# Re-tiling the dropout, matmul and layernorm kernel to 126-row groups with two large slots, looped engine programs and a GpSimd relay of load completions

A Trainium2 kernel in raw Bass, reviewed for correctness before it was run.

## The reference

~~~python
import numpy as np
import jax
import jax.numpy as jnp
def _softmax(x, axis=-1):
    return jax.nn.softmax(x, axis=axis)
def _gelu(x):
    return jax.nn.gelu(x, approximate=True)
def _silu(x):
    return jax.nn.silu(x)
def _sigmoid(x):
    return jax.nn.sigmoid(x)
def _layernorm(x, axis=-1, eps=1e-05):
    m = jnp.mean(x, axis=axis, keepdims=True)
    v = jnp.var(x, axis=axis, keepdims=True)
    return (x - m) / jnp.sqrt(v + eps)
def _scatter_add(tgt, idx, src, axis=0):
    return tgt.at[idx].add(src)
def _segment_sum(src, seg, n):
    return jax.ops.segment_sum(src, seg, n)
kernel_name = 'mk_adj_resnorm_d1_adj_r2_853fbe'
def setup_inputs(seed: int=0):
    np.random.seed(seed)
    _w = jnp.asarray
    def _rec_inputs():
        import jax
        import jax.numpy as jnp
        _gk = jax.random.key(seed)
        x = -0.000929 + 1 * jax.random.normal(jax.random.fold_in(_gk, 1), (8192, 64), jnp.float32)
        _a = jax.random.bernoulli(jax.random.fold_in(_gk, 2), 0.00195312, (8192, 8192))
        _a = jnp.logical_or(_a, jnp.swapaxes(_a, -1, -2))
        _a = jnp.logical_or(_a, jnp.eye(8192, dtype=bool))
        _af = _a.astype(jnp.float32)
        _af = _af * jax.random.uniform(jax.random.fold_in(_gk, 3), (8192, 8192), jnp.float32, 0.05, 1)
        adj = _af
        return (x, adj)
    x, adj = _rec_inputs()
    def _L0_gnn_setup():
        import jax, jax.numpy as jnp
        import numpy as np
        P_DROP = 0.1
        key = jax.random.key(seed)
        k1, k2, k3 = jax.random.split(key, 3)
        N, D = (8192, 64)
        x = jax.random.normal(k1, (N, D), dtype=jnp.float32)
        adj = jax.random.uniform(k2, (N, N), dtype=jnp.float32)
        u = jax.random.uniform(k3, (N, D), dtype=jnp.float32)
        return {'x': x, 'adj': adj, 'u': u}
    _L0_gnn_all = _L0_gnn_setup()
    _L0_gnn_in = {k: v for k, v in _L0_gnn_all.items() if k in ('u',)}
    del _L0_gnn_all
    return {'x': x, 'adj': adj, 'L0_gnn_u': _L0_gnn_in['u']}
def reference(x, adj, L0_gnn_u):
    import jax
    import jax.numpy as jnp
    def _L0_gnn_ref(x, adj, u):
        import jax, jax.numpy as jnp
        import numpy as np
        P_DROP = 0.1
        keep = (u >= P_DROP).astype(x.dtype)
        x_drop = x * keep / (1.0 - P_DROP)
        return jnp.matmul(adj, x_drop)
    x = _layernorm(x + _L0_gnn_ref(x, adj, L0_gnn_u), axis=-1)
    return x
_drawn_inputs = setup_inputs
def setup_inputs(seed=0):
    import zlib
    import numpy as np
    out = dict(_drawn_inputs(seed))
    spreads = {}
    factors = {}
    for name, (base, spread) in spreads.items():
        noise = np.random.default_rng([zlib.crc32(name.encode()), seed]).standard_normal(out[name].shape)
        drawn = base * np.exp(spread * noise) if base else spread * noise
        out[name] = jnp.asarray(drawn.astype(out[name].dtype))
    for name, factor in factors.items():
        out[name] = (out[name] * factor).astype(out[name].dtype)
    return out
~~~

## The kernel before

This version passed the check below.

~~~python
from contextlib import ExitStack
from concourse import mybir
P = 128
N = 8192
D = 64
CHUNKS = N // P
TILES = 2
PAIRS = CHUNKS // TILES
DMA = 16
WIDTH = 512
GROUPS = WIDTH // P
BLOCKS = 15
SLOTS = 4
PER_PIECE = PAIRS // SLOTS
ROW = PER_PIECE * TILES * WIDTH
NEXT_WIDTH = 384
NEXT_GROUPS = NEXT_WIDTH // P
NEXT = [(0, 0, 0, 10), (1, 10, 10, 18), (2, 18, 18, 24), (3, 24, 24, 29), (2, 23, 29, 32)]
FINAL = [(0, 8), (8, 16), (16, 22), (22, 26), (26, 29), (29, 31), (31, 32)]
STORED = 2
STORE_GROUPS = STORED * GROUPS
P_DROP = 0.1
EPS = 1e-5
def dropout_matmul_layernorm(nc, x, u, adj, adj_next, adj_final, out):
    fp32 = mybir.dt.float32
    ALU = mybir.AluOpType
    x_dram = x.rearrange("(p c) d -> p (c d)", p=P)
    u_dram = u.rearrange("(p c) d -> p (c d)", p=P)
    out_dram = out.rearrange("(p c) d -> p (c d)", p=P)
    with ExitStack() as ctx:
        def sbuf(name, shape):
            return ctx.enter_context(nc.sbuf_tensor(name, shape, fp32))
        def psum(name, shape):
            return ctx.enter_context(nc.psum_tensor(name, shape, fp32))
        def semaphore(name):
            return ctx.enter_context(nc.semaphore(name))
        x_sb = sbuf("x_sb", [P, CHUNKS, D])
        dropped = sbuf("dropped", [P, CHUNKS, D])
        raw = sbuf("raw", [P, SLOTS, ROW])
        eye = sbuf("eye", [P, P])
        join = sbuf("join", [P, D])
        sums = sbuf("sums", [P, WIDTH])
        final_sums = sbuf("final_sums", [P, P])
        rows = sbuf("rows", [P, GROUPS, D])
        stats = sbuf("stats", [P, GROUPS, 6])
        moments = sbuf("moments", [P, GROUPS, 2])
        var_eps = sbuf("var_eps", [P, GROUPS])
        minus_half = sbuf("minus_half", [P, GROUPS])
        rstd = sbuf("rstd", [P, GROUPS])
        normed = sbuf("normed", [P, STORE_GROUPS, D])
        final_stats = sbuf("final_stats", [P, 6])
        final_moments = sbuf("final_moments", [P, 2])
        final_var = sbuf("final_var", [P, 1])
        final_rstd = sbuf("final_rstd", [P, 1])
        final_normed = sbuf("final_normed", [P, D])
        acc = psum("acc", [P, WIDTH])
        turned = psum("turned", [P, STORE_GROUPS, D])
        final_acc = psum("final_acc", [P, WIDTH])
        final_turned = psum("final_turned", [P, WIDTH])
        x_loaded = semaphore("x_loaded")
        u_loaded = semaphore("u_loaded")
        raw_loaded = [semaphore(f"raw_loaded{s}") for s in range(SLOTS)]
        next_loaded = [semaphore(f"next_loaded{n}") for n in range(len(NEXT))]
        final_loaded = [semaphore(f"final_loaded{n}") for n in range(len(FINAL))]
        drop_scaled = semaphore("drop_scaled")
        x_dropped = semaphore("x_dropped")
        squares_zeroed = semaphore("squares_zeroed")
        join_half = semaphore("join_half")
        eye_ready = semaphore("eye_ready")
        join_ready = semaphore("join_ready")
        minus_half_ready = semaphore("minus_half_ready")
        multiplied = semaphore("multiplied")
        final_multiplied = semaphore("final_multiplied")
        sums_ready = semaphore("sums_ready")
        final_sums_ready = semaphore("final_sums_ready")
        block_turned = semaphore("block_turned")
        final_turned_ready = semaphore("final_turned_ready")
        rows_ready = semaphore("rows_ready")
        stats_ready = semaphore("stats_ready")
        moments_ready = semaphore("moments_ready")
        var_ready = semaphore("var_ready")
        rstd_ready = semaphore("rstd_ready")
        normed_ready = semaphore("normed_ready")
        out_stored = semaphore("out_stored")
        next_stored = semaphore("next_stored")
        final_stored = semaphore("final_stored")
        block = ctx.enter_context(nc.Block())
        def out_groups(first, n):
            return out_dram[:, first * D:(first + n) * D]
        @block.sync
        def _(sp):
            sp.dma_start(dropped[:, :, :], u_dram).then_inc(u_loaded, DMA)
            sp.dma_start(x_sb[:, :, :], x_dram).then_inc(x_loaded, DMA)
            for s in range(SLOTS):
                sp.dma_start(raw[:, s, :], adj[s]).then_inc(raw_loaded[s], DMA)
            with sp.Fori(1, BLOCKS) as b:
                for s in range(SLOTS):
                    sp.wait_ge(multiplied, (b - 1) * SLOTS + s + 1)
                    sp.dma_start(raw[:, s, :], adj[b * SLOTS + s]).then_inc(raw_loaded[s], DMA)
            pair = TILES * NEXT_WIDTH
            for n, (s, q_slot, q0, q1) in enumerate(NEXT):
                sp.wait_ge(multiplied, (BLOCKS - 1) * SLOTS + s + 1)
                sp.dma_start(raw[:, s, (q0 - q_slot) * pair:(q1 - q_slot) * pair],
                             adj_next[:, q0 * pair:q1 * pair]).then_inc(next_loaded[n], DMA)
            sp.wait_ge(multiplied, BLOCKS * SLOTS + 1)
            pair = TILES * P
            for n, (q0, q1) in enumerate(FINAL):
                sp.dma_start(raw[:, 0, q0 * pair:q1 * pair],
                             adj_final[:, q0 * pair:q1 * pair]).then_inc(final_loaded[n], DMA)
            sp.wait_ge(normed_ready, BLOCKS + 1)
            stored = (BLOCKS - 1) * GROUPS
            sp.dma_start(out_groups(stored, GROUPS + NEXT_GROUPS),
                         normed[:, 0:GROUPS + NEXT_GROUPS, :]).then_inc(next_stored, DMA)
            sp.wait_ge(normed_ready, BLOCKS + 2)
            sp.dma_start(out_groups(CHUNKS - 1, 1), final_normed[:, :]).then_inc(final_stored, DMA)
            sp.wait_ge(next_stored, DMA)
            sp.wait_ge(final_stored, DMA)
        @block.tensor
        def _(pe):
            def multiply(sum_bank, width, s, q_slot, q0, q1):
                for q in range(q0, q1):
                    for t in range(TILES):
                        start = ((q - q_slot) * TILES + t) * width
                        last = nc.tensor.matmul(sum_bank[t * D:(t + 1) * D, 0:width], dropped[:, t * PAIRS + q, :],
                                                raw[:, s, start:start + width],
                                                start=(q == 0), stop=(q == PAIRS - 1))
                return last
            def turn(groups):
                for i in range(groups):
                    last = nc.tensor.matmul(turned[:, i, :], sums[:, i * P:(i + 1) * P], join[:, :],
                                            start=True, stop=True)
                last.then_inc(block_turned, 1)
            pe.wait_ge(x_dropped, 1)
            pe.wait_ge(eye_ready, 1)
            pe.wait_ge(join_ready, 1)
            nc.tensor.matmul(final_turned[:, 0:D], eye[:, :], x_sb[:, CHUNKS - 1, :], start=True, stop=False)
            with pe.Fori(0, BLOCKS) as b:
                for s in range(SLOTS):
                    pe.wait_ge(raw_loaded[s], (b + 1) * DMA)
                    first = s * PER_PIECE
                    multiply(acc, WIDTH, s, first, first, first + PER_PIECE).then_inc(multiplied, 1)
                pe.wait_ge(sums_ready, b + 1)
                turn(GROUPS)
            for n, (s, q_slot, q0, q1) in enumerate(NEXT):
                pe.wait_ge(next_loaded[n], DMA)
                multiply(acc, NEXT_WIDTH, s, q_slot, q0, q1).then_inc(multiplied, 1)
            for n, (q0, q1) in enumerate(FINAL):
                if n == 1:
                    pe.wait_ge(sums_ready, BLOCKS + 1)
                    turn(NEXT_GROUPS)
                pe.wait_ge(final_loaded[n], DMA)
                last = multiply(final_acc, P, 0, 0, q0, q1)
            last.then_inc(final_multiplied, 1)
            pe.wait_ge(final_sums_ready, 1)
            nc.tensor.matmul(final_turned[:, 0:D], final_sums[:, :], join[:, :],
                             start=False, stop=True).then_inc(final_turned_ready, 1)
        @block.scalar
        def _(act):
            def take_sums(b, done, width):
                act.wait_ge(multiplied, done)
                if b:
                    act.wait_ge(rows_ready, b)
                nc.scalar.copy(sums[:, 0:width], acc[:, 0:width]).then_inc(sums_ready, 1)
            for b in range(BLOCKS):
                take_sums(b, (b + 1) * SLOTS, WIDTH)
                if b % STORED == STORED - 1:
                    act.wait_ge(normed_ready, b + 1)
                    act.dma_start(out_groups((b + 1 - STORED) * GROUPS, STORE_GROUPS),
                                  normed[:, :, :]).then_inc(out_stored, DMA)
            take_sums(BLOCKS, BLOCKS * SLOTS + len(NEXT), NEXT_WIDTH)
            act.wait_ge(final_multiplied, 1)
            nc.scalar.copy(final_sums[:, :], final_acc[:, 0:P]).then_inc(final_sums_ready, 1)
            act.wait_ge(out_stored, BLOCKS // STORED * DMA)
        @block.vector
        def _(dve):
            dve.wait_ge(u_loaded, DMA)
            nc.vector.tensor_scalar(dropped[:, :, :], dropped[:, :, :], P_DROP, 1.0 / (1.0 - P_DROP),
                                    ALU.is_ge, ALU.mult).then_inc(drop_scaled, 1)
            dve.wait_ge(drop_scaled, 1)
            dve.wait_ge(x_loaded, DMA)
            nc.vector.tensor_tensor(dropped[:, :, :], dropped[:, :, :], x_sb[:, :, :],
                                    ALU.mult).then_inc(x_dropped, 1)
            def normalise(b, groups):
                if b:
                    dve.wait_ge(normed_ready, b)
                dve.wait_ge(block_turned, b + 1)
                nc.vector.tensor_tensor(rows[:, 0:groups, :], turned[:, 0:groups, :],
                                        x_sb[:, b * GROUPS:b * GROUPS + groups, :], ALU.add).then_inc(rows_ready, 1)
                dve.wait_ge(rows_ready, b + 1)
                for i in range(groups):
                    last = nc.vector.bn_stats(stats[:, i, :], rows[:, i, :])
                last.then_inc(stats_ready, 1)
                dve.wait_ge(stats_ready, b + 1)
                for i in range(groups):
                    last = nc.vector.bn_aggr(moments[:, i, :], stats[:, i, :])
                last.then_inc(moments_ready, 1)
                dve.wait_ge(moments_ready, b + 1)
                nc.vector.tensor_scalar(var_eps[:, 0:groups], moments[:, 0:groups, 1], EPS, None,
                                        ALU.add).then_inc(var_ready, 1)
                dve.wait_ge(rstd_ready, b + 1)
                if b >= STORED:
                    dve.wait_ge(out_stored, b // STORED * DMA)
                for i in range(groups):
                    last = nc.vector.tensor_scalar(normed[:, b % STORED * GROUPS + i, :], rows[:, i, :],
                                                   moments[:, i, 0:1], rstd[:, i:i + 1], ALU.subtract, ALU.mult)
                last.then_inc(normed_ready, 1)
            for b in range(BLOCKS):
                normalise(b, GROUPS)
            normalise(BLOCKS, NEXT_GROUPS)
            dve.wait_ge(final_turned_ready, 1)
            nc.vector.bn_stats(final_stats[:, :], final_turned[:, 0:D]).then_inc(stats_ready, 1)
            dve.wait_ge(stats_ready, BLOCKS + 2)
            nc.vector.bn_aggr(final_moments[:, :], final_stats[:, :]).then_inc(moments_ready, 1)
            dve.wait_ge(moments_ready, BLOCKS + 2)
            nc.vector.tensor_scalar(final_var[:, :], final_moments[:, 1:2], EPS, None, ALU.add).then_inc(var_ready, 1)
            dve.wait_ge(rstd_ready, BLOCKS + 2)
            nc.vector.tensor_scalar(final_normed[:, :], final_turned[:, 0:D], final_moments[:, 0:1],
                                    final_rstd[:, 0:1], ALU.subtract, ALU.mult).then_inc(normed_ready, 1)
        @block.gpsimd
        def _(pool):
            nc.gpsimd.memset(minus_half[:, :], -0.5).then_inc(minus_half_ready, 1)
            nc.gpsimd.memset(eye[:, :], 0.0).then_inc(squares_zeroed, 1)
            nc.gpsimd.memset(join[:, :], 0.0).then_inc(squares_zeroed, 1)
            pool.wait_ge(squares_zeroed, 2)
            nc.gpsimd.affine_select(out=eye[:, :], in_=eye[:, :], compare_op=ALU.not_equal, fill=1.0,
                                    base=0, pattern=[[-1, P]], channel_multiplier=1).then_inc(eye_ready, 1)
            nc.gpsimd.affine_select(out=join[:, :], in_=join[:, :], compare_op=ALU.not_equal, fill=1.0,
                                    base=0, pattern=[[-1, D]], channel_multiplier=1).then_inc(join_half, 1)
            pool.wait_ge(join_half, 1)
            nc.gpsimd.affine_select(out=join[:, :], in_=join[:, :], compare_op=ALU.not_equal, fill=1.0,
                                    base=-D, pattern=[[-1, D]], channel_multiplier=1).then_inc(join_ready, 1)
            pool.wait_ge(minus_half_ready, 1)
            for b in range(BLOCKS + 1):
                groups = GROUPS if b < BLOCKS else NEXT_GROUPS
                pool.wait_ge(var_ready, b + 1)
                nc.gpsimd.tensor_tensor(rstd[:, 0:groups], var_eps[:, 0:groups], minus_half[:, 0:groups],
                                        ALU.pow).then_inc(rstd_ready, 1)
            pool.wait_ge(var_ready, BLOCKS + 2)
            nc.gpsimd.tensor_tensor(final_rstd[:, :], final_var[:, :], minus_half[:, 0:1],
                                    ALU.pow).then_inc(rstd_ready, 1)
def kernel(x, adj, L0_gnn_u):
    import numpy as np
    import concourse.bacc as bacc
    from concourse.bass_utils import run_bass_kernel_spmd
    by_group = np.asarray(adj).reshape(P, CHUNKS, P, CHUNKS).transpose(1, 2, 3, 0)
    def by_pair(groups):
        return groups.reshape(-1, P, TILES, PAIRS, P).transpose(1, 3, 2, 0, 4)
    split = BLOCKS * GROUPS
    full = by_group[:split].reshape(BLOCKS, GROUPS, P, TILES, SLOTS, PER_PIECE, P).transpose(0, 4, 2, 5, 3, 1, 6)
    arrays = {
        "x_dram": np.ascontiguousarray(x),
        "u_dram": np.ascontiguousarray(L0_gnn_u),
        "adj_dram": np.ascontiguousarray(full).reshape(BLOCKS * SLOTS, P, ROW),
        "adj_next_dram": np.ascontiguousarray(by_pair(by_group[split:CHUNKS - 1])).reshape(P, CHUNKS * NEXT_WIDTH),
        "adj_final_dram": np.ascontiguousarray(by_pair(by_group[CHUNKS - 1:])).reshape(P, CHUNKS * P),
    }
    nc = bacc.Bacc("TRN2", target_bir_lowering=False, num_devices=1)
    fp32 = mybir.dt.float32
    args = [nc.dram_tensor(name, a.shape, fp32, kind="ExternalInput").ap() for name, a in arrays.items()]
    out = nc.dram_tensor("out_dram", (N, D), fp32, kind="ExternalOutput").ap()
    dropout_matmul_layernorm(nc, *args, out)
    got = run_bass_kernel_spmd(nc, [arrays], core_ids=[0])
    return got.results[0]["out_dram"]
~~~

## The change

The output rows are regrouped as 126 × 64 plus a final 128, so sixteen equal blocks of width 504 replace fifteen blocks and an odd remainder. Each half-block of `adj` then becomes one load of 64,512 contiguous bytes per partition. The ACT, DVE and Pool programs become hardware loops, with `turned_free` and `out_stored` primed so that the first trip needs no special case. Pool turns whole-slot and partial-slot load completions into one counter, `landed`, so that PE can run a single loop over all blocks while the last loads arrive in shrinking parts.

~~~diff
--- before.py
+++ after.py
@@ -1,120 +1,139 @@
 from contextlib import ExitStack
-from concourse import mybir
+from concourse import bass, mybir
 P = 128
 N = 8192
 D = 64
 CHUNKS = N // P
 TILES = 2
 PAIRS = CHUNKS // TILES
 DMA = 16
-WIDTH = 512
-GROUPS = WIDTH // P
-BLOCKS = 15
-SLOTS = 4
-PER_PIECE = PAIRS // SLOTS
-ROW = PER_PIECE * TILES * WIDTH
-NEXT_WIDTH = 384
-NEXT_GROUPS = NEXT_WIDTH // P
-NEXT = [(0, 0, 0, 10), (1, 10, 10, 18), (2, 18, 18, 24), (3, 24, 24, 29), (2, 23, 29, 32)]
+ROWS = 126
+GROUPS = 4
+WIDTH = GROUPS * ROWS
+BLOCKS = CHUNKS // GROUPS
+PAIR = TILES * WIDTH
+SLOT_PAIRS = [(0, 16), (16, 32)]
+SLOTS = len(SLOT_PAIRS)
+SLOT = max(q1 - q0 for q0, q1 in SLOT_PAIRS) * PAIR
+PARTS = [(0, 0, 6), (0, 6, 11), (0, 11, 16), (1, 16, 22), (1, 22, 26), (1, 26, 29), (1, 29, 31), (1, 31, 32)]
+IN_SLOT = [sum(part[0] == s for part in PARTS) for s in range(SLOTS)]
 FINAL = [(0, 8), (8, 16), (16, 22), (22, 26), (26, 29), (29, 31), (31, 32)]
 STORED = 2
 STORE_GROUPS = STORED * GROUPS
+STORES = BLOCKS // STORED
 P_DROP = 0.1
 EPS = 1e-5
-def dropout_matmul_layernorm(nc, x, u, adj, adj_next, adj_final, out):
+def dropout_matmul_layernorm(nc, x, u, adj, adj_final, out):
     fp32 = mybir.dt.float32
     ALU = mybir.AluOpType
     x_dram = x.rearrange("(p c) d -> p (c d)", p=P)
     u_dram = u.rearrange("(p c) d -> p (c d)", p=P)
-    out_dram = out.rearrange("(p c) d -> p (c d)", p=P)
+    out_dram = out[0:ROWS * CHUNKS, :].rearrange("(p g) d -> p (g d)", p=ROWS)
     with ExitStack() as ctx:
         def sbuf(name, shape):
             return ctx.enter_context(nc.sbuf_tensor(name, shape, fp32))
         def psum(name, shape):
             return ctx.enter_context(nc.psum_tensor(name, shape, fp32))
         def semaphore(name):
             return ctx.enter_context(nc.semaphore(name))
         x_sb = sbuf("x_sb", [P, CHUNKS, D])
+        x_final = sbuf("x_final", [P, D])
         dropped = sbuf("dropped", [P, CHUNKS, D])
-        raw = sbuf("raw", [P, SLOTS, ROW])
+        raw = sbuf("raw", [P, SLOTS, SLOT])
         eye = sbuf("eye", [P, P])
         join = sbuf("join", [P, D])
         sums = sbuf("sums", [P, WIDTH])
         final_sums = sbuf("final_sums", [P, P])
-        rows = sbuf("rows", [P, GROUPS, D])
-        stats = sbuf("stats", [P, GROUPS, 6])
-        moments = sbuf("moments", [P, GROUPS, 2])
-        var_eps = sbuf("var_eps", [P, GROUPS])
+        rows = sbuf("rows", [ROWS, GROUPS, D])
+        stats = sbuf("stats", [ROWS, GROUPS, 6])
+        moments = sbuf("moments", [ROWS, GROUPS, 2])
+        var_eps = sbuf("var_eps", [ROWS, GROUPS])
         minus_half = sbuf("minus_half", [P, GROUPS])
-        rstd = sbuf("rstd", [P, GROUPS])
-        normed = sbuf("normed", [P, STORE_GROUPS, D])
+        rstd = sbuf("rstd", [ROWS, GROUPS])
+        normed = sbuf("normed", [ROWS, STORE_GROUPS, D])
         final_stats = sbuf("final_stats", [P, 6])
         final_moments = sbuf("final_moments", [P, 2])
         final_var = sbuf("final_var", [P, 1])
         final_rstd = sbuf("final_rstd", [P, 1])
         final_normed = sbuf("final_normed", [P, D])
-        acc = psum("acc", [P, WIDTH])
+        acc = psum("acc", [P, 512])
         turned = psum("turned", [P, STORE_GROUPS, D])
-        final_acc = psum("final_acc", [P, WIDTH])
-        final_turned = psum("final_turned", [P, WIDTH])
+        final_acc = psum("final_acc", [P, 512])
+        final_turned = psum("final_turned", [P, 512])
         x_loaded = semaphore("x_loaded")
+        x_final_loaded = semaphore("x_final_loaded")
         u_loaded = semaphore("u_loaded")
         raw_loaded = [semaphore(f"raw_loaded{s}") for s in range(SLOTS)]
-        next_loaded = [semaphore(f"next_loaded{n}") for n in range(len(NEXT))]
+        part_loaded = [semaphore(f"part_loaded{n}") for n in range(len(PARTS))]
         final_loaded = [semaphore(f"final_loaded{n}") for n in range(len(FINAL))]
+        landed = semaphore("landed")
         drop_scaled = semaphore("drop_scaled")
         x_dropped = semaphore("x_dropped")
         squares_zeroed = semaphore("squares_zeroed")
         join_half = semaphore("join_half")
         eye_ready = semaphore("eye_ready")
         join_ready = semaphore("join_ready")
-        minus_half_ready = semaphore("minus_half_ready")
         multiplied = semaphore("multiplied")
         final_multiplied = semaphore("final_multiplied")
         sums_ready = semaphore("sums_ready")
         final_sums_ready = semaphore("final_sums_ready")
         block_turned = semaphore("block_turned")
         final_turned_ready = semaphore("final_turned_ready")
+        turned_free = semaphore("turned_free")
         rows_ready = semaphore("rows_ready")
         stats_ready = semaphore("stats_ready")
         moments_ready = semaphore("moments_ready")
+        minus_half_ready = semaphore("minus_half_ready")
         var_ready = semaphore("var_ready")
         rstd_ready = semaphore("rstd_ready")
         normed_ready = semaphore("normed_ready")
         out_stored = semaphore("out_stored")
-        next_stored = semaphore("next_stored")
+        last_stored = semaphore("last_stored")
         final_stored = semaphore("final_stored")
         block = ctx.enter_context(nc.Block())
-        def out_groups(first, n):
-            return out_dram[:, first * D:(first + n) * D]
         @block.sync
         def _(sp):
+            def load_part(b, n):
+                s, q0, q1 = PARTS[n]
+                q_slot = SLOT_PAIRS[s][0]
+                sp.dma_start(raw[:, s, (q0 - q_slot) * PAIR:(q1 - q_slot) * PAIR],
+                             adj[b, :, q0 * PAIR:q1 * PAIR]).then_inc(part_loaded[n], DMA)
+            def load_slot(b, s):
+                q0, q1 = SLOT_PAIRS[s]
+                sp.dma_start(raw[:, s, 0:(q1 - q0) * PAIR],
+                             adj[b, :, q0 * PAIR:q1 * PAIR]).then_inc(raw_loaded[s], DMA)
             sp.dma_start(dropped[:, :, :], u_dram).then_inc(u_loaded, DMA)
             sp.dma_start(x_sb[:, :, :], x_dram).then_inc(x_loaded, DMA)
+            sp.dma_start(x_final[:, :], x[ROWS * CHUNKS:N, :]).then_inc(x_final_loaded, DMA)
             for s in range(SLOTS):
-                sp.dma_start(raw[:, s, :], adj[s]).then_inc(raw_loaded[s], DMA)
-            with sp.Fori(1, BLOCKS) as b:
+                load_slot(0, s)
+            with sp.Fori(1, BLOCKS - 2) as b:
                 for s in range(SLOTS):
                     sp.wait_ge(multiplied, (b - 1) * SLOTS + s + 1)
-                    sp.dma_start(raw[:, s, :], adj[b * SLOTS + s]).then_inc(raw_loaded[s], DMA)
-            pair = TILES * NEXT_WIDTH
-            for n, (s, q_slot, q0, q1) in enumerate(NEXT):
-                sp.wait_ge(multiplied, (BLOCKS - 1) * SLOTS + s + 1)
-                sp.dma_start(raw[:, s, (q0 - q_slot) * pair:(q1 - q_slot) * pair],
-                             adj_next[:, q0 * pair:q1 * pair]).then_inc(next_loaded[n], DMA)
-            sp.wait_ge(multiplied, BLOCKS * SLOTS + 1)
+                    load_slot(b, s)
+            for s in range(SLOTS - 1):
+                sp.wait_ge(multiplied, (BLOCKS - 3) * SLOTS + s + 1)
+                load_slot(BLOCKS - 2, s)
+            sp.wait_ge(multiplied, (BLOCKS - 2) * SLOTS)
+            for n, (s, q0, q1) in enumerate(PARTS):
+                if s == SLOTS - 1:
+                    load_part(BLOCKS - 2, n)
+            for n, (s, q0, q1) in enumerate(PARTS):
+                if q0 == SLOT_PAIRS[s][0]:
+                    sp.wait_ge(multiplied, (BLOCKS - 2) * SLOTS + s + 1)
+                load_part(BLOCKS - 1, n)
+            sp.wait_ge(multiplied, (BLOCKS - 1) * SLOTS + 1)
             pair = TILES * P
             for n, (q0, q1) in enumerate(FINAL):
                 sp.dma_start(raw[:, 0, q0 * pair:q1 * pair],
                              adj_final[:, q0 * pair:q1 * pair]).then_inc(final_loaded[n], DMA)
+            sp.wait_ge(normed_ready, BLOCKS)
+            sp.dma_start(out_dram[:, (CHUNKS - STORE_GROUPS) * D:CHUNKS * D],
+                         normed[:, :, :]).then_inc(last_stored, DMA)
             sp.wait_ge(normed_ready, BLOCKS + 1)
-            stored = (BLOCKS - 1) * GROUPS
-            sp.dma_start(out_groups(stored, GROUPS + NEXT_GROUPS),
-                         normed[:, 0:GROUPS + NEXT_GROUPS, :]).then_inc(next_stored, DMA)
-            sp.wait_ge(normed_ready, BLOCKS + 2)
-            sp.dma_start(out_groups(CHUNKS - 1, 1), final_normed[:, :]).then_inc(final_stored, DMA)
-            sp.wait_ge(next_stored, DMA)
+            sp.dma_start(out[ROWS * CHUNKS:N, :], final_normed[:, :]).then_inc(final_stored, DMA)
+            sp.wait_ge(last_stored, DMA)
             sp.wait_ge(final_stored, DMA)
         @block.tensor
         def _(pe):
             def multiply(sum_bank, width, s, q_slot, q0, q1):
@@ -124,54 +143,50 @@
                         last = nc.tensor.matmul(sum_bank[t * D:(t + 1) * D, 0:width], dropped[:, t * PAIRS + q, :],
                                                 raw[:, s, start:start + width],
                                                 start=(q == 0), stop=(q == PAIRS - 1))
                 return last
-            def turn(groups):
-                for i in range(groups):
-                    last = nc.tensor.matmul(turned[:, i, :], sums[:, i * P:(i + 1) * P], join[:, :],
+            pe.wait_ge(x_dropped, 1)
+            pe.wait_ge(x_final_loaded, DMA)
+            pe.wait_ge(eye_ready, 1)
+            pe.wait_ge(join_ready, 1)
+            nc.tensor.matmul(final_turned[:, 0:D], eye[:, :], x_final[:, :], start=True, stop=False)
+            with pe.Fori(0, BLOCKS) as b:
+                for n, (s, q0, q1) in enumerate(PARTS):
+                    pe.wait_ge(landed, b * len(PARTS) + n + 1)
+                    last = multiply(acc, WIDTH, s, SLOT_PAIRS[s][0], q0, q1)
+                    if q1 == SLOT_PAIRS[s][1]:
+                        last.then_inc(multiplied, 1)
+                pe.wait_ge(sums_ready, b + 1)
+                for i in range(GROUPS):
+                    last = nc.tensor.matmul(turned[0:ROWS, i, :], sums[:, i * ROWS:(i + 1) * ROWS], join[:, :],
                                             start=True, stop=True)
                 last.then_inc(block_turned, 1)
-            pe.wait_ge(x_dropped, 1)
-            pe.wait_ge(eye_ready, 1)
-            pe.wait_ge(join_ready, 1)
-            nc.tensor.matmul(final_turned[:, 0:D], eye[:, :], x_sb[:, CHUNKS - 1, :], start=True, stop=False)
-            with pe.Fori(0, BLOCKS) as b:
-                for s in range(SLOTS):
-                    pe.wait_ge(raw_loaded[s], (b + 1) * DMA)
-                    first = s * PER_PIECE
-                    multiply(acc, WIDTH, s, first, first, first + PER_PIECE).then_inc(multiplied, 1)
-                pe.wait_ge(sums_ready, b + 1)
-                turn(GROUPS)
-            for n, (s, q_slot, q0, q1) in enumerate(NEXT):
-                pe.wait_ge(next_loaded[n], DMA)
-                multiply(acc, NEXT_WIDTH, s, q_slot, q0, q1).then_inc(multiplied, 1)
             for n, (q0, q1) in enumerate(FINAL):
-                if n == 1:
-                    pe.wait_ge(sums_ready, BLOCKS + 1)
-                    turn(NEXT_GROUPS)
                 pe.wait_ge(final_loaded[n], DMA)
                 last = multiply(final_acc, P, 0, 0, q0, q1)
             last.then_inc(final_multiplied, 1)
             pe.wait_ge(final_sums_ready, 1)
             nc.tensor.matmul(final_turned[:, 0:D], final_sums[:, :], join[:, :],
                              start=False, stop=True).then_inc(final_turned_ready, 1)
         @block.scalar
         def _(act):
-            def take_sums(b, done, width):
-                act.wait_ge(multiplied, done)
-                if b:
-                    act.wait_ge(rows_ready, b)
-                nc.scalar.copy(sums[:, 0:width], acc[:, 0:width]).then_inc(sums_ready, 1)
-            for b in range(BLOCKS):
-                take_sums(b, (b + 1) * SLOTS, WIDTH)
-                if b % STORED == STORED - 1:
-                    act.wait_ge(normed_ready, b + 1)
-                    act.dma_start(out_groups((b + 1 - STORED) * GROUPS, STORE_GROUPS),
-                                  normed[:, :, :]).then_inc(out_stored, DMA)
-            take_sums(BLOCKS, BLOCKS * SLOTS + len(NEXT), NEXT_WIDTH)
+            def take_sums(b):
+                act.wait_ge(multiplied, b * SLOTS + SLOTS)
+                act.wait_ge(turned_free, b + 1)
+                nc.scalar.copy(sums[:, :], acc[:, 0:WIDTH]).then_inc(sums_ready, 1)
+            act.sem_inc(turned_free, 1)
+            act.sem_inc(out_stored, DMA)
+            with act.Fori(0, STORES - 1) as r:
+                for k in range(STORED):
+                    take_sums(r * STORED + k)
+                act.wait_ge(normed_ready, r * STORED + STORED)
+                act.dma_start(out_dram[:, bass.ds(r * (STORE_GROUPS * D), STORE_GROUPS * D)],
+                              normed[:, :, :]).then_inc(out_stored, DMA)
+            for b in range(BLOCKS - STORED, BLOCKS):
+                take_sums(b)
             act.wait_ge(final_multiplied, 1)
             nc.scalar.copy(final_sums[:, :], final_acc[:, 0:P]).then_inc(final_sums_ready, 1)
-            act.wait_ge(out_stored, BLOCKS // STORED * DMA)
+            act.wait_ge(out_stored, STORES * DMA)
         @block.vector
         def _(dve):
             dve.wait_ge(u_loaded, DMA)
             nc.vector.tensor_scalar(dropped[:, :, :], dropped[:, :, :], P_DROP, 1.0 / (1.0 - P_DROP),
@@ -179,46 +194,57 @@
             dve.wait_ge(drop_scaled, 1)
             dve.wait_ge(x_loaded, DMA)
             nc.vector.tensor_tensor(dropped[:, :, :], dropped[:, :, :], x_sb[:, :, :],
                                     ALU.mult).then_inc(x_dropped, 1)
-            def normalise(b, groups):
-                if b:
-                    dve.wait_ge(normed_ready, b)
-                dve.wait_ge(block_turned, b + 1)
-                nc.vector.tensor_tensor(rows[:, 0:groups, :], turned[:, 0:groups, :],
-                                        x_sb[:, b * GROUPS:b * GROUPS + groups, :], ALU.add).then_inc(rows_ready, 1)
-                dve.wait_ge(rows_ready, b + 1)
-                for i in range(groups):
-                    last = nc.vector.bn_stats(stats[:, i, :], rows[:, i, :])
-                last.then_inc(stats_ready, 1)
-                dve.wait_ge(stats_ready, b + 1)
-                for i in range(groups):
-                    last = nc.vector.bn_aggr(moments[:, i, :], stats[:, i, :])
-                last.then_inc(moments_ready, 1)
-                dve.wait_ge(moments_ready, b + 1)
-                nc.vector.tensor_scalar(var_eps[:, 0:groups], moments[:, 0:groups, 1], EPS, None,
-                                        ALU.add).then_inc(var_ready, 1)
-                dve.wait_ge(rstd_ready, b + 1)
-                if b >= STORED:
-                    dve.wait_ge(out_stored, b // STORED * DMA)
-                for i in range(groups):
-                    last = nc.vector.tensor_scalar(normed[:, b % STORED * GROUPS + i, :], rows[:, i, :],
-                                                   moments[:, i, 0:1], rstd[:, i:i + 1], ALU.subtract, ALU.mult)
-                last.then_inc(normed_ready, 1)
-            for b in range(BLOCKS):
-                normalise(b, GROUPS)
-            normalise(BLOCKS, NEXT_GROUPS)
+            with dve.Fori(0, STORES) as r:
+                for k in range(STORED):
+                    b = r * STORED + k
+                    dve.wait_ge(block_turned, b + 1)
+                    nc.vector.tensor_tensor(rows[:, :, :], turned[0:ROWS, 0:GROUPS, :],
+                                            x_sb[0:ROWS, bass.ds(b * GROUPS, GROUPS), :],
+                                            ALU.add).then_inc(turned_free, 1)
+                    dve.wait_ge(turned_free, b + 2)
+                    for i in range(GROUPS):
+                        last = nc.vector.bn_stats(stats[:, i, :], rows[:, i, :])
+                    last.then_inc(stats_ready, 1)
+                    dve.wait_ge(stats_ready, b + 1)
+                    dve.nop(nofuse=True)
+                    for i in range(GROUPS):
+                        last = nc.vector.bn_aggr(moments[:, i, :], stats[:, i, :])
+                    last.then_inc(moments_ready, 1)
+                    dve.wait_ge(moments_ready, b + 1)
+                    nc.vector.tensor_scalar(var_eps[:, :], moments[:, :, 1], EPS, None,
+                                            ALU.add).then_inc(var_ready, 1)
+                    dve.wait_ge(rstd_ready, b + 1)
+                    if k == 0:
+                        dve.wait_ge(out_stored, (r + 1) * DMA)
+                    for i in range(GROUPS):
+                        last = nc.vector.tensor_scalar(normed[:, k * GROUPS + i, :], rows[:, i, :],
+                                                       moments[:, i, 0:1], rstd[:, i:i + 1],
+                                                       ALU.subtract, ALU.mult)
+                    last.then_inc(normed_ready, 1)
+                    dve.wait_ge(normed_ready, b + 1)
             dve.wait_ge(final_turned_ready, 1)
             nc.vector.bn_stats(final_stats[:, :], final_turned[:, 0:D]).then_inc(stats_ready, 1)
-            dve.wait_ge(stats_ready, BLOCKS + 2)
+            dve.wait_ge(stats_ready, BLOCKS + 1)
             nc.vector.bn_aggr(final_moments[:, :], final_stats[:, :]).then_inc(moments_ready, 1)
-            dve.wait_ge(moments_ready, BLOCKS + 2)
+            dve.wait_ge(moments_ready, BLOCKS + 1)
             nc.vector.tensor_scalar(final_var[:, :], final_moments[:, 1:2], EPS, None, ALU.add).then_inc(var_ready, 1)
-            dve.wait_ge(rstd_ready, BLOCKS + 2)
+            dve.wait_ge(rstd_ready, BLOCKS + 1)
             nc.vector.tensor_scalar(final_normed[:, :], final_turned[:, 0:D], final_moments[:, 0:1],
                                     final_rstd[:, 0:1], ALU.subtract, ALU.mult).then_inc(normed_ready, 1)
         @block.gpsimd
         def _(pool):
+            def rsqrt(b):
+                pool.wait_ge(var_ready, b + 1)
+                nc.gpsimd.tensor_tensor(rstd[:, :], var_eps[:, :], minus_half[0:ROWS, :],
+                                        ALU.pow).then_inc(rstd_ready, 1)
+            def pass_slot(b, s):
+                pool.wait_ge(raw_loaded[s], b * DMA + DMA)
+                pool.sem_inc(landed, IN_SLOT[s])
+            def pass_part(n, loads):
+                pool.wait_ge(part_loaded[n], loads * DMA)
+                pool.sem_inc(landed, 1)
             nc.gpsimd.memset(minus_half[:, :], -0.5).then_inc(minus_half_ready, 1)
             nc.gpsimd.memset(eye[:, :], 0.0).then_inc(squares_zeroed, 1)
             nc.gpsimd.memset(join[:, :], 0.0).then_inc(squares_zeroed, 1)
             pool.wait_ge(squares_zeroed, 2)
@@ -229,31 +255,40 @@
             pool.wait_ge(join_half, 1)
             nc.gpsimd.affine_select(out=join[:, :], in_=join[:, :], compare_op=ALU.not_equal, fill=1.0,
                                     base=-D, pattern=[[-1, D]], channel_multiplier=1).then_inc(join_ready, 1)
             pool.wait_ge(minus_half_ready, 1)
-            for b in range(BLOCKS + 1):
-                groups = GROUPS if b < BLOCKS else NEXT_GROUPS
-                pool.wait_ge(var_ready, b + 1)
-                nc.gpsimd.tensor_tensor(rstd[:, 0:groups], var_eps[:, 0:groups], minus_half[:, 0:groups],
-                                        ALU.pow).then_inc(rstd_ready, 1)
-            pool.wait_ge(var_ready, BLOCKS + 2)
+            pass_slot(0, 0)
+            with pool.Fori(0, BLOCKS - 2) as b:
+                for s in range(1, SLOTS):
+                    pass_slot(b, s)
+                pass_slot(b + 1, 0)
+                rsqrt(b)
+            for s in range(1, SLOTS - 1):
+                pass_slot(BLOCKS - 2, s)
+            for n, (s, q0, q1) in enumerate(PARTS):
+                if s == SLOTS - 1:
+                    pass_part(n, 1)
+            for n, (s, q0, q1) in enumerate(PARTS):
+                pass_part(n, 2 if s == SLOTS - 1 else 1)
+                if n == 1:
+                    rsqrt(BLOCKS - 2)
+            rsqrt(BLOCKS - 1)
+            pool.wait_ge(var_ready, BLOCKS + 1)
             nc.gpsimd.tensor_tensor(final_rstd[:, :], final_var[:, :], minus_half[:, 0:1],
                                     ALU.pow).then_inc(rstd_ready, 1)
 def kernel(x, adj, L0_gnn_u):
     import numpy as np
     import concourse.bacc as bacc
     from concourse.bass_utils import run_bass_kernel_spmd
-    by_group = np.asarray(adj).reshape(P, CHUNKS, P, CHUNKS).transpose(1, 2, 3, 0)
-    def by_pair(groups):
-        return groups.reshape(-1, P, TILES, PAIRS, P).transpose(1, 3, 2, 0, 4)
-    split = BLOCKS * GROUPS
-    full = by_group[:split].reshape(BLOCKS, GROUPS, P, TILES, SLOTS, PER_PIECE, P).transpose(0, 4, 2, 5, 3, 1, 6)
+    adj = np.asarray(adj)
+    split = ROWS * CHUNKS
+    full = adj[:split].reshape(ROWS, BLOCKS, GROUPS, P, TILES, PAIRS).transpose(1, 3, 5, 4, 2, 0)
+    final = adj[split:].reshape(P, P, TILES, PAIRS).transpose(1, 3, 2, 0)
     arrays = {
         "x_dram": np.ascontiguousarray(x),
         "u_dram": np.ascontiguousarray(L0_gnn_u),
-        "adj_dram": np.ascontiguousarray(full).reshape(BLOCKS * SLOTS, P, ROW),
-        "adj_next_dram": np.ascontiguousarray(by_pair(by_group[split:CHUNKS - 1])).reshape(P, CHUNKS * NEXT_WIDTH),
-        "adj_final_dram": np.ascontiguousarray(by_pair(by_group[CHUNKS - 1:])).reshape(P, CHUNKS * P),
+        "adj_dram": np.ascontiguousarray(full).reshape(BLOCKS, P, PAIRS * PAIR),
+        "adj_final_dram": np.ascontiguousarray(final).reshape(P, CHUNKS * P),
     }
     nc = bacc.Bacc("TRN2", target_bir_lowering=False, num_devices=1)
     fp32 = mybir.dt.float32
     args = [nc.dram_tensor(name, a.shape, fp32, kind="ExternalInput").ap() for name, a in arrays.items()]
~~~

## The check

The check is the build for the chip, then a run in the instruction-level simulator with its race detector on. The run must end, and the outputs must be finite and agree with the reference within bounds. The ways it can end:

A. it passes
B. a data race: two accesses to the same memory (SBUF, PSUM or DRAM) that nothing orders, a PSUM bank conflict among them
C. a semaphore race: a wait that different increments can meet, or an increment or clear that is not ordered with a wait and can change what the wait sees
D. deadlock or hang: instructions wait on each other for ever, whether the build finds the cycle, the simulator stops, or the run times out
E. NaN or inf turns up in an output or on the way
F. wrong values: finite, but they differ from the reference by more than the check allows
G. a read of memory that was never written or still holds another tile's data, or an access out of bounds
H. the build refuses the kernel: no space, an operand or instruction that the hardware rules do not allow, or a check of the builder such as low-precision accumulation
I. the chip stops the program with an error

## The review, before the run

**Layout.** 126·64 = 8064, and the final group holds the remaining 128 rows. `full` transposes to (block, p, q, t, group, row), which matches `start = ((q - q_slot) * TILES + t) * width` and `dropped[:, t * PAIRS + q, :]`. Output row `p*64 + g` matches `x_sb[0:ROWS, bass.ds(b * GROUPS, GROUPS), :]`, with a largest offset of 60 + 4 = 64. The last rows get their residual from `x_final`, and PE waits on `x_final_loaded`.

**Space.** `raw` is 2·16128·4 = 126 KiB, and all of SBUF comes to about 164 KiB. A slot row is 64,512 bytes, under 64 KiB. `acc` uses 504 of 512 columns, and the four PSUM tensors take one bank each. FINAL needs 8192 floats in slot 0, which holds 16128.

**Loads.** `raw_loaded[0]` gets loads for blocks 0 to 14, and Pool waits up to 15·16. `raw_loaded[1]` gets blocks 0 to 13, and Pool waits up to 14·16. Parts 3–7 load twice and are awaited at 16 and then 32; parts 0–2 load once. Each reload waits on `multiplied`: 27 for (14, 0), 28 for the block 14 parts, 29 and 30 for block 15, and 31 for FINAL. PE raises that count only after consuming the slot, so two loads never share a semaphore in flight.

**`landed`.** Only Pool increments it: 3, then fourteen trips of 5 + 3 give 115 = 14·8 + 3. Five parts give 120, and eight more give 128. PE waits for `b * len(PARTS) + n + 1`, at most 128. An increment of 3 or 5 may pass several waits, but the whole slot has landed by then.

**`acc`, `sums`, `turned`.** PE waits `sums_ready` ≥ b+1 before turning block b, so the next block cannot overwrite `acc` during the ACT copy. ACT waits `turned_free` ≥ b+1, meaning the DVE add of block b−1 is done. That add followed `block_turned`, so `sums` is free. The same chain keeps PE off `turned` while DVE reads it. The four `start=True` matmuls into `turned` use disjoint columns and never accumulate, so clearing the written bits does no harm.

**Primed semaphores.** `turned_free` is incremented by ACT once and then by DVE. DVE's first increment lies behind ACT's own wait for 1, so the increments are ordered. `out_stored` starts with 16 from ACT. DVE waits (r+1)·16, so at r = 7 it needs 128 = 16 + 7·16, exactly the seven looped stores. Each store is issued only after DVE has waited for the one before it, so store increments never mix.

This is the place that deserves the least trust. The Trainium skill's DMA page asks for a dedicated semaphore that is 0 at first DMA use, and `act.sem_inc(out_stored, DMA)` departs from that. The counts remain unambiguous multiples of 16.

**DVE scratch.** `dve.wait_ge(normed_ready, b + 1)` at the end of each trip frees `rows`, `moments` and `rstd`. `moments_ready` protects `stats`, and `rstd_ready` protects `var_eps`. The added `dve.nop(nofuse=True)` stands behind the `stats_ready` wait and keeps program order.

**Deadlock.** In trip b, Pool waits for slot (b+1, 0) before `rsqrt(b)`. That load needs PE to finish slot 0 of block b, which needs the DVE add of b−2 and therefore `rsqrt(b-3)`, already done. ACT's store wait for block 2r+1 needs `rsqrt(2r+1)`, which does not need ACT's next copy. In the tail, `rsqrt(14)` after part 1 needs only block 14, fully passed at 120. Final totals of 17 for `stats_ready`, `moments_ready`, `var_ready`, `rstd_ready` and `normed_ready` match their waits.

**Initialisation and numerics.** Every column read from `raw`, `acc`, `sums` and `turned[0:ROWS, 0:GROUPS]` is written first. The arithmetic is unchanged. SP and ACT wait for all stores.

Chances: A 0.84, B 0.03, C 0.04, D 0.02, E 0.005, F 0.01, G 0.01, H 0.04, I 0.005.
Forecast: A

## The result

The version passed the check. It also gave the right result on a Trainium2 chip.

## Why

The version passed the check and was right on a Trainium2 chip. No earlier try and no run with a part left out is shown, so the reasons below come from the code and its counts. The slips named are not run.

**`landed`.** PE waits on one counter, `pe.wait_ge(landed, b * len(PARTS) + n + 1)`, while loads complete on ten semaphores. Pool waits for each load, then adds the number of parts it covers. `IN_SLOT` is [3, 5], so the count goes 3, then 14 trips of 5 + 3 to 115, then five parts to 120 and eight to 128. Pool adds in PE's order: slot 1 of block b, then slot 0 of block b+1. Adding a whole slot's count before its wait would let PE read bytes not yet landed.

**Refilling `raw`.** Each reload follows the `multiplied` increment that ends the use of the old bytes. The values are 27 for slot 0 of block 14, 28 for its parts in slot 1, 29 and 30 for block 15, and 31 for FINAL. PE makes each increment only after Pool has passed the old load, so two loads of one semaphore never overlap. A wait one lower for FINAL would let the load overwrite slot 0 while PE still reads block 15.

**`turned_free`.** ACT primes it with 1, so the add of block b brings it to b+2. ACT's wait for b+1 therefore proves the add of block b−1, and with it the turn before it. That frees `sums` for the copy. It also keeps PE off `turned`, because PE turns block b only after that copy, through `sums_ready`. DVE's own wait before `bn_stats` is `dve.wait_ge(turned_free, b + 2)`. With b + 1 there it would be met before the add had finished, and `rows` could be read too early.

**`normed` and `out_stored`.** ACT primes 16, and DVE waits `(r + 1) * DMA` before writing the first half. At r = 7 that is 128 = 16 + 7·16. The first store starts only after `normed_ready` reaches 2, which lies behind DVE's wait for the primed 16. Each later store lies behind DVE's wait for the one before it. Store increments therefore never mix, and each wait has one meaning.

**DVE scratch.** `dve.wait_ge(normed_ready, b + 1)` closes each block, so the next add does not overwrite `rows` while the normalising instructions read it. It also keeps Pool's next `rstd` write behind those reads, because the next `var_ready` comes later.

**Progress.** In Pool's trip b, `pass_slot(b + 1, 0)` stands before `rsqrt(b)`. The load it waits for needs PE to finish slot 0 of block b, hence ACT's copy of block b−1. When b is odd and at least 3, ACT's store wait for block b−2 stands before that copy and needs `rsqrt(b-2)`. Pool has already issued it in an earlier trip, so no cycle closes.

**Layout.** 126·64 + 128 = 8192. The host transpose gives (block, p, q, t, group, row), which matches `start = ((q - q_slot) * TILES + t) * width`. Output and residual both use row p·64 + group, and the last 128 rows use `x_final`.

The evidence does not settle whether `dve.nop(nofuse=True)` is needed, how close the numbers came to the bounds, or what the new layout does to speed.

## On a chip

A simulator pass alone leaves open whether a semaphore already at 16 before its first DMA is safe, since the Trainium skill's page "DMA: Bandwidth & Descriptors" asks for 0 at first DMA use. It also leaves open how a 126-partition store completes: by that page's rule 126 splits over 14 engines, so two of the sixteen increments come at once, and the code allows for that because it waits for full multiples of 16 with one store in flight. The chip result was right, which agrees with this for that run and proves no general rule.

## The review in hindsight

The forecast of A was right. What decided it was carrying the counters through to real totals: `landed` to 115, 120 and 128, and `out_stored` to "128 = 16 + 7·16, exactly the seven looped stores". The place it trusted least, the primed `out_stored`, was named with the rule it departs from. The order of DVE's wait and ACT's store settles its counts, though not the rule itself.

One step is too short. The review says the load "needs the DVE add of b−2 and therefore `rsqrt(b-3)`". For odd b from 3 on, ACT's store wait comes before its copy of block b−1, so the true need is `rsqrt(b-2)`. The review's next sentence does take up that store wait, and Pool has issued that `rsqrt` too, so the conclusion stands. The review also did not work out how a 126-partition store raises its semaphore. Its remark that the `nop` "keeps program order" explains nothing about why the instruction is there.

## What to carry to other kernels

When a semaphore is primed so that a loop needs no special first trip, recount every wait on it, including the producer engine's own wait, and show that the priming is ordered before the first real increment. Priming a semaphore that DMAs increment also departs from the Trainium skill's DMA page, which asks for 0 at first DMA use, and one right run proves no general rule. When one engine relays many completions into a single counter, check that it adds in the consumer's order and that the totals agree at each change from loop to tail. For stores that share a semaphore and are waited for one by one, wait for full multiples of 16 and keep one in flight, since the Trainium skill's DMA page says intermediate values do not tell which bytes have landed.
